# A change to a kernel

A Trainium2 kernel in raw Bass. Each change is traced through the code before it is run; then its result is given, and at the end why.

## The inputs

From the reference program:

~~~python
kernel_name = 'mk_adaln_ffn_d1_seqx_r8_5d811b'
~~~

The reference program's inputs, by name, type and shape:

~~~text
x: float32 [128, 32, 256]
itok_B_1_198: int32 [128]
L0_cond_weights: float32 [200, 32, 32]
L0_ffn_gate_w: float32 [256, 8]
L0_ffn_up_w: float32 [256, 1024]
L0_ffn_down_w: float32 [1024, 256]
L0_ffn_expert_weight: float32 [256, 256]
L0_ffn_ln_gamma: float32 [256]
L0_ffn_ln_beta: float32 [256]
~~~

## The kernel

This version passes the check below.

~~~python
from contextlib import ExitStack
import concourse.bass as bass
from concourse import mybir
P = 128
ROWS_B, C, T, D = 128, 32, 256, 32
INTER, NEXP = 1024, 8
EPS = 1e-5
Q = P // C
GROUPS = ROWS_B // Q
TILES = 4
BLOCKS = GROUPS // TILES
TOK = TILES * P
K = T // P
CH = INTER // P
EG = T + NEXP
UPB = 4
HALF = CH // 2
UP_PARTS = 2
UP_COLS = INTER // UP_PARTS
DOWN_PARTS = 4
DOWN_CH = CH // DOWN_PARTS
WARM = 26
def adaln_ffn(nc, x, cond, cond_w, gate_w, up_w, down_w, expert_w, gamma, beta, out):
    f32, f32r, i32, bf16 = mybir.dt.float32, mybir.dt.float32r, mybir.dt.int32, mybir.dt.bfloat16
    ALU, ACT = mybir.AluOpType, mybir.ActivationFunctionType
    x_rows = x.rearrange("b c t -> (b c) t").rearrange("(g p) t -> p g t", p=P)
    out_rows = out.rearrange("b c t -> (b c) t").rearrange("(g p) t -> p g t", p=P)
    up_rows = up_w.rearrange("(k p) i -> p k i", p=P)
    table = cond_w.rearrange("s c d -> s (c d)")
    ctx = ExitStack()
    with ctx:
        def sb(name, shape, dt=f32):
            return ctx.enter_context(nc.sbuf_tensor(name, shape, dt))
        def bank(name):
            return ctx.enter_context(nc.psum_tensor(name, [P, 512], f32))
        def sem(name):
            return ctx.enter_context(nc.semaphore(name))
        up_hi = sb("up_hi", [P, K, INTER], f32r)
        up_lo = sb("up_lo", [P, K, INTER], f32r)
        down_hl = sb("down_hl", [P, CH, 2, T], f32r)
        eg_hi = sb("eg_hi", [P, K, EG], f32r)
        eg_lo = sb("eg_lo", [P, K, EG], f32r)
        eg_raw = sb("eg_raw", [P, K, EG])
        gamma_b = sb("gamma_b", [P, T])
        beta_b = sb("beta_b", [P, T])
        x_sb = sb("x_sb", [P, GROUPS, T])
        wd = sb("wd", [P, GROUPS, P])
        cond_col = sb("cond_col", [P, 1], i32)
        warm = sb("warm", [P, 512], bf16)
        hid_hi = sb("hid_hi", [P, 2, K, TOK], f32r)
        hid_lo = sb("hid_lo", [P, 2, K, TOK], f32r)
        relu = sb("relu", [P, 2, TOK])
        square = sb("square", [P, 2, TOK])
        sq_hi = sb("sq_hi", [P, 2, CH, TOK], f32r)
        sq_lo = sb("sq_lo", [P, 2, CH, TOK], f32r)
        top8 = sb("top8", [P, 8])
        scale = sb("scale", [P, 2])
        moe = sb("moe", [P, 2, TILES, T])
        y_half = sb("y_half", [P, T])
        y = sb("y", [P, 2, T])
        stats = sb("stats", [P, 6])
        meanvar = sb("meanvar", [P, 2, 2])
        var_eps = sb("var_eps", [P, 2])
        minus_half = sb("minus_half", [P, 1])
        rstd = sb("rstd", [P, 2])
        result = sb("result", [P, 2, TILES, T])
        result_flat = result[:, :, :, :].rearrange("p a b t -> p (a b t)")
        up_raw = result_flat.rearrange("p (k i) -> p k i", k=K)
        down_raw = result_flat.rearrange("p (c t) -> p c t", c=CH)
        moe_flat = moe[:, :, :, :].rearrange("p a b t -> p (a b t)")
        w_first = moe_flat[0:TILES * Q, 0:C * D]
        w_all = moe_flat[:, C * D:2 * C * D]
        first_dram = nc.dram_tensor("w_first_by_batch", [TILES * Q, C * D], f32, kind="Internal").ap()
        all_dram = nc.dram_tensor("w_by_batch", [ROWS_B, C * D], f32, kind="Internal").ap()
        first_by_q = first_dram.rearrange("(g q) (c d) -> q c g d", q=Q, c=C)
        all_by_q = all_dram.rearrange("(g q) (c d) -> q c g d", q=Q, c=C)
        up_ps = [bank(f"up_ps{n}") for n in range(UPB)]
        hid_ps = bank("hid_ps")
        moe_ps = bank("moe_ps")
        down_ps = [bank(f"down_ps{n}") for n in range(2)]
        x_landed = [sem(f"x_landed{j}") for j in range(BLOCKS)]
        up_landed = [sem(f"up_landed{n}") for n in range(UP_PARTS)]
        cond_landed, down_landed, eg_landed, ln_landed = map(
            sem, ("cond_landed", "down_landed", "eg_landed", "ln_landed"))
        first_gathered, all_gathered, first_written, all_written = map(
            sem, ("first_gathered", "all_gathered", "first_written", "all_written"))
        wd_landed = [sem("wd_landed_block0"), sem("wd_landed_block1"), sem("wd_landed_rest")]
        result_moved = [sem("result_moved_even"), sem("result_moved_odd")]
        warm_ready, consts_ready = map(sem, ("warm_ready", "consts_ready"))
        wd_zeroed = [sem("wd_zeroed_block0"), sem("wd_zeroed_rest")]
        up_hi_ready, up_lo_ready, down_hi_ready, down_lo_ready, eg_hi_ready, eg_lo_ready = map(
            sem, ("up_hi_ready", "up_lo_ready", "down_hi_ready", "down_lo_ready", "eg_hi_ready", "eg_lo_ready"))
        hid_done, up_done, moe_done, down_done = map(sem, ("hid_done", "up_done", "moe_done", "down_done"))
        hid_hi_done, relu_done, sq_hi_done, moe_scaled = map(
            sem, ("hid_hi_done", "relu_done", "sq_hi_done", "moe_scaled"))
        hid_lo_done, square_done, top8_done, scale_done = map(
            sem, ("hid_lo_done", "square_done", "top8_done", "scale_done"))
        y_half_done, y_done, bn_done, stats_done, var_eps_done, centred, result_done = map(
            sem, ("y_half_done", "y_done", "bn_done", "stats_done", "var_eps_done", "centred", "result_done"))
        sq_lo_done, xb_done, rstd_done = map(sem, ("sq_lo_done", "xb_done", "rstd_done"))
        def wait(eng, s, count):
            if count > 0:
                eng.wait_ge(s, count)
        def groups(j):
            return slice(TILES * j, TILES * j + TILES)
        def up_cols(part):
            return slice(UP_COLS * part, UP_COLS * (part + 1))
        def down_chunks(part):
            return slice(DOWN_CH * part, DOWN_CH * (part + 1))
        def round_at(j):
            return (4, 6) if j == 0 else (2, 4)
        def round_bank(j, k):
            return moe_ps if j == 0 and k == 1 else hid_ps
        def last_tile(j, t):
            return j == BLOCKS - 1 and t == TILES - 1
        block = ctx.enter_context(nc.Block())
        @block.sync
        def _(sp):
            sp.dma_start(cond_col[:, :], cond.rearrange("(b o) -> b o", o=1)).then_inc(cond_landed, 16)
            sp.dma_start(x_sb[:, groups(0), :], x_rows[:, groups(0), :]).then_inc(x_landed[0], 16)
            sp.dma_start(up_raw[:, :, up_cols(0)], up_rows[:, :, up_cols(0)]).then_inc(up_landed[0], 16)
            sp.wait_ge(first_gathered, 16)
            sp.dma_start(first_dram, w_first).then_inc(first_written, 16)
            sp.dma_start(up_raw[:, :, up_cols(1)], up_rows[:, :, up_cols(1)]).then_inc(up_landed[1], 16)
            sp.wait_ge(wd_zeroed[0], 1)
            sp.wait_ge(first_written, 16)
            for q in range(Q):
                sp.dma_start(wd[C * q:C * q + C, groups(0), D * q:D * q + D], first_by_q[q]) \
                    .then_inc(wd_landed[0], 16)
            sp.dma_start(eg_raw[:, :, 0:T], expert_w.rearrange("(k p) h -> p k h", p=P)).then_inc(eg_landed, 16)
            sp.dma_start(eg_raw[:, :, T:EG], gate_w.rearrange("(k p) e -> p k e", p=P)).then_inc(eg_landed, 16)
            sp.wait_ge(all_gathered, 16)
            sp.dma_start(all_dram, w_all).then_inc(all_written, 16)
            sp.dma_start(x_sb[:, groups(1), :], x_rows[:, groups(1), :]).then_inc(x_landed[1], 16)
            sp.wait_ge(wd_zeroed[1], 1)
            sp.wait_ge(all_written, 16)
            for q in range(Q):
                sp.dma_start(wd[C * q:C * q + C, groups(1), D * q:D * q + D], all_by_q[q, :, groups(1), :]) \
                    .then_inc(wd_landed[1], 16)
            sp.wait_ge(up_lo_ready, UP_PARTS)
            sp.dma_start(down_raw[:, :, :], down_w.rearrange("(c p) h -> p c h", p=P)).then_inc(down_landed, 16)
            later = slice(2 * TILES, GROUPS)
            for q in range(Q):
                sp.dma_start(wd[C * q:C * q + C, later, D * q:D * q + D], all_by_q[q, :, later, :]) \
                    .then_inc(wd_landed[2], 16)
            sp.dma_start(beta_b[:, :], beta.rearrange("(o t) -> o t", o=1).to_broadcast([P, T])) \
                .then_inc(ln_landed, 16)
            sp.dma_start(gamma_b[:, :], gamma.rearrange("(o t) -> o t", o=1).to_broadcast([P, T])) \
                .then_inc(ln_landed, 16)
            for j in range(2, BLOCKS):
                sp.dma_start(x_sb[:, groups(j), :], x_rows[:, groups(j), :]).then_inc(x_landed[j], 16)
            for j in range(BLOCKS - 1):
                sp.wait_ge(result_done, TILES * j + TILES)
                sp.dma_start(out_rows[:, groups(j), :], result[:, j % 2, :, :]).then_inc(result_moved[j % 2], 16)
            for t in range(TILES):
                n = TILES * (BLOCKS - 1) + t
                sp.wait_ge(result_done, n + 1)
                sp.dma_start(out_rows[:, n:n + 1, :], result[:, 1, t:t + 1, :]).then_inc(result_moved[1], 16)
            sp.wait_ge(result_moved[0], 16 * (BLOCKS // 2))
            sp.wait_ge(result_moved[1], 16 * (BLOCKS // 2 - 1 + TILES))
        @block.tensor
        def _(pe):
            def conditioning(j, k):
                if k == 0:
                    pe.wait_ge(x_landed[j], 16)
                    pe.wait_ge(wd_landed[min(j, 2)], 16 * Q)
                if j > 0:
                    pe.wait_ge(hid_lo_done, K * j + k)
                for t in range(TILES):
                    g = TILES * j + t
                    mm = pe.matmul(round_bank(j, k)[:, P * t:P * t + P], x_sb[:, g, P * k:P * k + P], wd[:, g, :],
                                   start=True, stop=True)
                mm.then_inc(hid_done, 1)
            def up(j, c):
                if j == 0 and c % (CH // UP_PARTS) == 0:
                    pe.wait_ge(up_hi_ready, c // (CH // UP_PARTS) + 1)
                if c == 0:
                    pe.wait_ge(hid_hi_done, K * j + 1)
                wait(pe, square_done, CH * j + c - UPB + 1)
                dst, par = up_ps[c % UPB][:, :], j % 2
                def product(w, k, h, n):
                    return pe.matmul(dst, w[:, k, P * c:P * c + P], h[:, par, k, :], start=(n == 0),
                                     stop=(n == 3 * K - 1))
                product(up_hi, 0, hid_hi, 0)
                if j == 0 and c % (CH // UP_PARTS) == 0:
                    pe.wait_ge(up_lo_ready, c // (CH // UP_PARTS) + 1)
                product(up_lo, 0, hid_hi, 1)
                if c == 0:
                    pe.wait_ge(hid_hi_done, K * j + 2)
                product(up_hi, 1, hid_hi, 2)
                product(up_lo, 1, hid_hi, 3)
                if c == 0:
                    pe.wait_ge(hid_lo_done, K * j + 1)
                product(up_hi, 0, hid_lo, 4)
                if c == 0:
                    pe.wait_ge(hid_lo_done, K * j + 2)
                product(up_hi, 1, hid_lo, 5).then_inc(up_done, 1)
            def down(j, t, half):
                n = TILES * j + t
                if half == 0:
                    wait(pe, y_done, n - 1)
                if j == 0 and t == 0:
                    pe.wait_ge(down_hi_ready, DOWN_PARTS // 2 * (half + 1))
                    pe.wait_ge(down_lo_ready, DOWN_PARTS // 2 * (half + 1))
                if t == 0:
                    pe.wait_ge(sq_hi_done, CH * j + HALF * (half + 1))
                    pe.wait_ge(sq_lo_done, CH * j + HALF * (half + 1))
                dst, par = down_ps[t % 2], j % 2
                for c in range(HALF * half, HALF * half + HALF):
                    a_hi = sq_hi[:, par, c, P * t:P * t + P]
                    a_lo = sq_lo[:, par, c, P * t:P * t + P]
                    if last_tile(j, t):
                        pe.matmul(dst[:, 0:T], a_hi, down_hl[:, c, 0, :], start=(c == 0), stop=False)
                        pe.matmul(dst[:, 0:T], a_hi, down_hl[:, c, 1, :], start=False, stop=False)
                        mm = pe.matmul(dst[:, 0:T], a_lo, down_hl[:, c, 0, :], start=False, stop=(c == CH - 1))
                    else:
                        pe.matmul(dst[:, :], a_hi, down_hl[:, c, :, :].rearrange("p s t -> p (s t)"),
                                  start=(c == 0), stop=False)
                        mm = pe.matmul(dst[:, T:2 * T], a_lo, down_hl[:, c, 0, :], start=False, stop=(c == CH - 1))
                if half == 1:
                    mm.then_inc(down_done, 1)
            def experts(j, t):
                if j == 0 and t == 0:
                    pe.wait_ge(eg_hi_ready, 1)
                    pe.wait_ge(eg_lo_ready, 1)
                wait(pe, moe_scaled, TILES * j + t)
                dst, par = moe_ps[:, 0:EG], j % 2
                for k in range(K):
                    a_hi = hid_hi[:, par, k, P * t:P * t + P]
                    a_lo = hid_lo[:, par, k, P * t:P * t + P]
                    pe.matmul(dst, a_hi, eg_lo[:, k, :], start=(k == 0), stop=False)
                    pe.matmul(dst, a_lo, eg_hi[:, k, :], start=False, stop=False)
                    mm = pe.matmul(dst, a_hi, eg_hi[:, k, :], start=False, stop=(k == K - 1))
                mm.then_inc(moe_done, 1)
            pe.wait_ge(warm_ready, 1)
            for _ in range(WARM):
                pe.matmul(up_ps[0][:, :], warm[:, 0:P], warm[:, :], start=True, stop=True)
            conditioning(0, 0)
            conditioning(0, 1)
            for j in range(BLOCKS + 1):
                for c in range(CH):
                    if j < BLOCKS:
                        up(j, c)
                    if j > 0:
                        down(j - 1, c // 2, c % 2)
                    if j < BLOCKS and c % 2 == 1:
                        experts(j, c // 2)
                    if j + 1 < BLOCKS and c in round_at(j):
                        conditioning(j + 1, round_at(j).index(c))
        @block.scalar
        def _(act):
            def hidden(j, k):
                act.wait_ge(hid_done, K * j + k + 1)
                act.activation(hid_hi[:, j % 2, k, :], round_bank(j, k)[:, :], ACT.Copy).then_inc(hid_hi_done, 1)
            def scale_moe(j, t):
                n = TILES * j + t
                act.wait_ge(scale_done, n + 1)
                act.activation(moe[:, j % 2, t, :], moe_ps[:, 0:T], ACT.Copy, scale=scale[:, t % 2:t % 2 + 1]) \
                    .then_inc(moe_scaled, 1)
            def rectify(j, c):
                n = CH * j + c
                act.wait_ge(up_done, n + 1)
                wait(act, square_done, n - 1)
                act.activation(relu[:, c % 2, :], up_ps[c % UPB][:, :], ACT.Relu).then_inc(relu_done, 1)
                act.wait_ge(relu_done, n + 1)
                act.activation(sq_hi[:, j % 2, c, :], relu[:, c % 2, :], ACT.Square).then_inc(sq_hi_done, 1)
            def split_up(part):
                act.wait_ge(up_landed[part], 16)
                act.activation(up_hi[:, :, up_cols(part)], up_raw[:, :, up_cols(part)], ACT.Copy) \
                    .then_inc(up_hi_ready, 1)
            def split_down(part):
                if part == 0:
                    act.wait_ge(down_landed, 16)
                act.activation(down_hl[:, down_chunks(part), 0, :], down_raw[:, down_chunks(part), :], ACT.Copy) \
                    .then_inc(down_hi_ready, 1)
            split_up(0)
            split_up(1)
            act.wait_ge(eg_landed, 32)
            act.activation(eg_hi[:, :, :], eg_raw[:, :, :], ACT.Copy).then_inc(eg_hi_ready, 1)
            hidden(0, 0)
            hidden(0, 1)
            for j in range(BLOCKS):
                for c in range(CH):
                    if c % 2 == 0 and c > 0:
                        scale_moe(j, c // 2 - 1)
                    if c == 0 and j > 0:
                        scale_moe(j - 1, TILES - 1)
                    if j + 1 < BLOCKS and c - 1 in round_at(j):
                        hidden(j + 1, round_at(j).index(c - 1))
                    rectify(j, c)
                    if j == 0 and c >= CH - DOWN_PARTS:
                        split_down(c - (CH - DOWN_PARTS))
            scale_moe(BLOCKS - 1, TILES - 1)
        @block.vector
        def _(dve):
            def hidden(j, k):
                dve.wait_ge(hid_hi_done, K * j + k + 1)
                dve.tensor_tensor(hid_lo[:, j % 2, k, :], round_bank(j, k)[:, :],
                                  hid_hi[:, j % 2, k, :].bitcast(f32), ALU.subtract).then_inc(hid_lo_done, 1)
            def square_up(j, c):
                n = CH * j + c
                dve.wait_ge(relu_done, n + 1)
                wait(dve, sq_lo_done, n - 1)
                dve.scalar_tensor_tensor(square[:, c % 2, :], up_ps[c % UPB][:, :], 0.0, relu[:, c % 2, :],
                                         ALU.max, ALU.mult).then_inc(square_done, 1)
            def gate(j, t):
                n = TILES * j + t
                dve.wait_ge(moe_done, n + 1)
                dve.max(top8[:, :], moe_ps[:, T:EG]).then_inc(top8_done, 1)
                dve.wait_ge(top8_done, n + 1)
                wait(dve, moe_scaled, n - 1)
                dve.tensor_scalar(scale[:, t % 2:t % 2 + 1], top8[:, 0:1], top8[:, 1:2], None, ALU.add) \
                    .then_inc(scale_done, 1)
            def total(j, t):
                n = TILES * j + t
                dve.wait_ge(down_done, n + 1)
                dve.wait_ge(moe_scaled, n + 1)
                if j == BLOCKS - 1 and t >= 2:
                    dve.wait_ge(result_done, n - 1)
                if last_tile(j, t):
                    dve.tensor_tensor(y[:, t % 2, :], down_ps[t % 2][:, 0:T], moe[:, j % 2, t, :], ALU.add) \
                        .then_inc(y_done, 1)
                else:
                    dve.tensor_tensor(y_half[:, :], down_ps[t % 2][:, T:2 * T], moe[:, j % 2, t, :], ALU.add) \
                        .then_inc(y_half_done, 1)
                    dve.wait_ge(y_half_done, n + 1)
                    dve.tensor_tensor(y[:, t % 2, :], down_ps[t % 2][:, 0:T], y_half[:, :], ALU.add) \
                        .then_inc(y_done, 1)
                dve.wait_ge(y_done, n + 1)
                dve.bn_stats(stats[:, :], y[:, t % 2, :]).then_inc(bn_done, 1)
            def moments(j, t):
                n = TILES * j + t
                dve.wait_ge(bn_done, n + 1)
                dve.bn_aggr(meanvar[:, t % 2, :], stats[:, :]).then_inc(stats_done, 1)
                dve.wait_ge(stats_done, n + 1)
                dve.tensor_scalar(var_eps[:, t % 2:t % 2 + 1], meanvar[:, t % 2, 1:2], EPS, None, ALU.add) \
                    .then_inc(var_eps_done, 1)
                dve.scalar_tensor_tensor(y[:, t % 2, :], y[:, t % 2, :], meanvar[:, t % 2, 0:1], gamma_b[:, :],
                                         ALU.subtract, ALU.mult).then_inc(centred, 1)
            def finish(j, t):
                n = TILES * j + t
                dve.wait_ge(centred, n + 1)
                dve.wait_ge(rstd_done, n + 1)
                if t == 0:
                    dve.wait_ge(xb_done, 2 * j + 2)
                    wait(dve, result_moved[j % 2], 16 * (j // 2))
                dve.scalar_tensor_tensor(result[:, j % 2, t, :], y[:, t % 2, :], rstd[:, t % 2:t % 2 + 1],
                                         x_sb[:, TILES * j + t, :], ALU.mult, ALU.add).then_inc(result_done, 1)
            def split_up(part):
                dve.wait_ge(up_hi_ready, part + 1)
                dve.tensor_tensor(up_lo[:, :, up_cols(part)], up_raw[:, :, up_cols(part)],
                                  up_hi[:, :, up_cols(part)].bitcast(f32), ALU.subtract).then_inc(up_lo_ready, 1)
            def split_down(part):
                dve.wait_ge(down_hi_ready, part + 1)
                dve.tensor_tensor(down_hl[:, down_chunks(part), 1, :], down_raw[:, down_chunks(part), :],
                                  down_hl[:, down_chunks(part), 0, :].bitcast(f32), ALU.subtract) \
                    .then_inc(down_lo_ready, 1)
            dve.memset(warm[:, :], 1.0).then_inc(warm_ready, 1)
            dve.memset(wd[:, groups(0), :], 0.0).then_inc(wd_zeroed[0], 1)
            split_up(0)
            split_up(1)
            dve.wait_ge(eg_hi_ready, 1)
            dve.tensor_tensor(eg_lo[:, :, :], eg_raw[:, :, :], eg_hi[:, :, :].bitcast(f32), ALU.subtract) \
                .then_inc(eg_lo_ready, 1)
            hidden(0, 0)
            hidden(0, 1)
            for j in range(BLOCKS + 1):
                for c in range(CH):
                    if j + 1 < BLOCKS and c - 1 in round_at(j):
                        hidden(j + 1, round_at(j).index(c - 1))
                    if j < BLOCKS:
                        square_up(j, c)
                    if j > 0 and c % 2 == 1:
                        if j == 1 and c == 1:
                            dve.wait_ge(ln_landed, 32)
                        total(j - 1, c // 2)
                    if j < BLOCKS and c % 2 == 1:
                        gate(j, c // 2)
                    if j > 0 and c % 2 == 1:
                        moments(j - 1, c // 2)
                        if j < BLOCKS:
                            finish(j - 1, c // 2)
                        elif c > 1:
                            finish(j - 1, c // 2 - 1)
                    if j == 0 and c >= CH - DOWN_PARTS:
                        split_down(c - (CH - DOWN_PARTS))
            finish(BLOCKS - 1, TILES - 1)
        @block.gpsimd
        def _(pool):
            def split_square(j, c):
                n = CH * j + c
                pool.wait_ge(square_done, n + 1)
                pool.wait_ge(sq_hi_done, n + 1)
                pool.tensor_tensor(sq_lo[:, j % 2, c, :], square[:, c % 2, :], sq_hi[:, j % 2, c, :].bitcast(f32),
                                   ALU.subtract).then_inc(sq_lo_done, 1)
            def add_beta(j, half):
                pool.wait_ge(hid_done, K * j + K)
                if j == 0 and half == 0:
                    pool.wait_ge(ln_landed, 32)
                part = slice(TILES * j + 2 * half, TILES * j + 2 * half + 2)
                pool.tensor_tensor(x_sb[:, part, :], x_sb[:, part, :],
                                   beta_b[:, :].unsqueeze(1).to_broadcast([P, 2, T]), ALU.add).then_inc(xb_done, 1)
            def inverse_std(j, t):
                n = TILES * j + t
                pool.wait_ge(var_eps_done, n + 1)
                pool.tensor_tensor(rstd[:, t % 2:t % 2 + 1], var_eps[:, t % 2:t % 2 + 1], minus_half[:, :], ALU.pow) \
                    .then_inc(rstd_done, 1)
            pool.memset(minus_half[:, :], -0.5).then_inc(consts_ready, 1)
            pool.wait_ge(cond_landed, 16)
            pool.indirect_dma_start(
                out=w_first, out_offset=None, in_=table,
                in_offset=bass.IndirectOffsetOnAxis(ap=cond_col[0:TILES * Q, 0:1], axis=0)) \
                .then_inc(first_gathered, 16)
            pool.indirect_dma_start(
                out=w_all, out_offset=None, in_=table,
                in_offset=bass.IndirectOffsetOnAxis(ap=cond_col[:, 0:1], axis=0)).then_inc(all_gathered, 16)
            pool.memset(wd[:, TILES:GROUPS, :], 0.0).then_inc(wd_zeroed[1], 1)
            pool.wait_ge(consts_ready, 1)
            for j in range(BLOCKS + 1):
                for c in range(CH):
                    if j < BLOCKS:
                        split_square(j, c)
                    if j < BLOCKS and c in (CH - 4, CH - 2):
                        add_beta(j, (c - CH + 4) // 2)
                    if j > 0 and c % 2 == 1:
                        inverse_std(j - 1, c // 2)
_INS = ["x", "itok_B_1_198", "L0_cond_weights", "L0_ffn_gate_w", "L0_ffn_up_w", "L0_ffn_down_w",
        "L0_ffn_expert_weight", "L0_ffn_ln_gamma", "L0_ffn_ln_beta"]
_OUT = ((ROWS_B, C, T), "float32")
def kernel(**inputs):
    import numpy as _np
    import concourse.bacc as _bacc
    from concourse import mybir as _mybir
    from concourse.bass_utils import run_bass_kernel_spmd as _run
    nc = _bacc.Bacc("TRN2", target_bir_lowering=False, num_devices=1)
    arrays, args = {}, []
    for name in _INS:
        a = _np.ascontiguousarray(inputs[name])
        arrays[f"in_{name}_dram"] = a
        args.append(nc.dram_tensor(f"in_{name}_dram", a.shape, _mybir.dt.from_np(a.dtype), kind="ExternalInput").ap())
    shape, dtype = _OUT
    args.append(nc.dram_tensor("out_0_dram", shape, _mybir.dt.from_np(_np.dtype(dtype)), kind="ExternalOutput").ap())
    adaln_ffn(nc, *args)
    r = _run(nc, [arrays], core_ids=[0])
    return r.results[0]["out_0_dram"]
~~~

## The check

Each version is built for the chip and then run in the instruction-level simulator with its race detector on. The run must end, and the outputs must be finite and agree with the reference within bounds. A version can fail by a data race, a semaphore race, a deadlock, NaN or inf, wrong values, a read of memory that it has not written, or a refusal by the build. The simulator fills memory that was never written with NaN and refuses most reads of bytes that still belong to an earlier tile. The race detector takes semaphore waits and drains, with what follows from them, as order. Queue order serves between TensorE's matmuls and transposes, except in the row-tile case below; on another engine it does not order a compute instruction's write after an earlier compute instruction's read, whatever the distance. It also counts as data races, when nothing orders them, two engines on one PSUM bank and 32-partition quadrant, reads included; two matmuls from different row tiles of one tiling mode into one bank and quadrant; and two Pool instructions in which different Q7 cores both read or both write the same 16 partitions, the cores being counted from each operand's start partition. A wait on an engine's compute instruction covers its earlier compute instructions. Most reads of SBUF or PSUM bytes last written under another tensor's name are refused, padding included.

## Change 1, to the kernel above

~~~diff
--- before.py
+++ after.py
@@ -19,7 +19,10 @@
 UP_COLS = INTER // UP_PARTS
 DOWN_PARTS = 4
 DOWN_CH = CH // DOWN_PARTS
-WARM = 26
+WARM = 20
+SPLIT_DOWN_AT = [(0, 5), (0, 6), (0, 7), (1, 0)]
+PAIR = 2
+SPAN = Q * (PAIR - 1) + 1
 def adaln_ffn(nc, x, cond, cond_w, gate_w, up_w, down_w, expert_w, gamma, beta, out):
     f32, f32r, i32, bf16 = mybir.dt.float32, mybir.dt.float32r, mybir.dt.int32, mybir.dt.bfloat16
     ALU, ACT = mybir.AluOpType, mybir.ActivationFunctionType
@@ -27,6 +30,7 @@
     out_rows = out.rearrange("b c t -> (b c) t").rearrange("(g p) t -> p g t", p=P)
     up_rows = up_w.rearrange("(k p) i -> p k i", p=P)
     table = cond_w.rearrange("s c d -> s (c d)")
+    table_rows = cond_w.rearrange("s c d -> (s c) d")
     ctx = ExitStack()
     with ctx:
         def sb(name, shape, dt=f32):
@@ -46,6 +50,13 @@
         x_sb = sb("x_sb", [P, GROUPS, T])
         wd = sb("wd", [P, GROUPS, P])
         cond_col = sb("cond_col", [P, 1], i32)
+        cond_row = sb("cond_row", [1, TILES * Q], i32)
+        cond_span = sb("cond_span", [P, SPAN], i32)
+        partition = sb("partition", [P, 1], i32)
+        chan = sb("chan", [P, 1], i32)
+        rows = sb("rows", [P, PAIR], i32)
+        w_pair = sb("w_pair", [P, PAIR, D])
+        table_loaded = sb("table_loaded", [P, 1])
         warm = sb("warm", [P, 512], bf16)
         hid_hi = sb("hid_hi", [P, 2, K, TOK], f32r)
         hid_lo = sb("hid_lo", [P, 2, K, TOK], f32r)
@@ -66,13 +77,10 @@
         result = sb("result", [P, 2, TILES, T])
         result_flat = result[:, :, :, :].rearrange("p a b t -> p (a b t)")
         up_raw = result_flat.rearrange("p (k i) -> p k i", k=K)
-        down_raw = result_flat.rearrange("p (c t) -> p c t", c=CH)
+        down_raw = x_sb[:, GROUPS - CH:GROUPS, :]
         moe_flat = moe[:, :, :, :].rearrange("p a b t -> p (a b t)")
-        w_first = moe_flat[0:TILES * Q, 0:C * D]
         w_all = moe_flat[:, C * D:2 * C * D]
-        first_dram = nc.dram_tensor("w_first_by_batch", [TILES * Q, C * D], f32, kind="Internal").ap()
         all_dram = nc.dram_tensor("w_by_batch", [ROWS_B, C * D], f32, kind="Internal").ap()
-        first_by_q = first_dram.rearrange("(g q) (c d) -> q c g d", q=Q, c=C)
         all_by_q = all_dram.rearrange("(g q) (c d) -> q c g d", q=Q, c=C)
         up_ps = [bank(f"up_ps{n}") for n in range(UPB)]
         hid_ps = bank("hid_ps")
@@ -82,11 +90,14 @@
         up_landed = [sem(f"up_landed{n}") for n in range(UP_PARTS)]
         cond_landed, down_landed, eg_landed, ln_landed = map(
             sem, ("cond_landed", "down_landed", "eg_landed", "ln_landed"))
-        first_gathered, all_gathered, first_written, all_written = map(
-            sem, ("first_gathered", "all_gathered", "first_written", "all_written"))
-        wd_landed = [sem("wd_landed_block0"), sem("wd_landed_block1"), sem("wd_landed_rest")]
+        cond_row_landed, cond_pair_landed = map(sem, ("cond_row_landed", "cond_pair_landed"))
+        pair_gathered = [sem(f"pair_gathered_group{g}") for g in range(PAIR)]
+        wd_first_landed = {g: sem(f"wd_landed_group{g}") for g in range(PAIR, TILES)}
+        all_gathered, all_written = map(sem, ("all_gathered", "all_written"))
+        wd_landed = [None, sem("wd_landed_block1"), sem("wd_landed_rest")]
         result_moved = [sem("result_moved_even"), sem("result_moved_odd")]
-        warm_ready, consts_ready = map(sem, ("warm_ready", "consts_ready"))
+        warm_ready, consts_ready, partition_ready, chan_ready, rows_ready, spread_done = map(
+            sem, ("warm_ready", "consts_ready", "partition_ready", "chan_ready", "rows_ready", "spread_done"))
         wd_zeroed = [sem("wd_zeroed_block0"), sem("wd_zeroed_rest")]
         up_hi_ready, up_lo_ready, down_hi_ready, down_lo_ready, eg_hi_ready, eg_lo_ready = map(
             sem, ("up_hi_ready", "up_lo_ready", "down_hi_ready", "down_lo_ready", "eg_hi_ready", "eg_lo_ready"))
@@ -113,41 +124,49 @@
             return moe_ps if j == 0 and k == 1 else hid_ps
         def last_tile(j, t):
             return j == BLOCKS - 1 and t == TILES - 1
+        def conditions(engine, g):
+            _, values = nc.values_load_multi_w_load_instructions(
+                cond_row[0:1, Q * g:Q * g + Q], [engine],
+                skip_runtime_bounds_check_because="a condition is an index into the table by the kernel's contract")
+            return values
+        def weights_of(row):
+            return cond_w[bass.ds(row, 1), :, :].rearrange("s c d -> (s c) d")
         block = ctx.enter_context(nc.Block())
         @block.sync
         def _(sp):
-            sp.dma_start(cond_col[:, :], cond.rearrange("(b o) -> b o", o=1)).then_inc(cond_landed, 16)
+            sp.dma_start(cond_row[:, :], cond.rearrange("(o b) -> o b", o=1)[:, 0:TILES * Q]) \
+                .then_inc(cond_row_landed, 16)
             sp.dma_start(x_sb[:, groups(0), :], x_rows[:, groups(0), :]).then_inc(x_landed[0], 16)
-            sp.dma_start(up_raw[:, :, up_cols(0)], up_rows[:, :, up_cols(0)]).then_inc(up_landed[0], 16)
-            sp.wait_ge(first_gathered, 16)
-            sp.dma_start(first_dram, w_first).then_inc(first_written, 16)
+            sp.wait_ge(cond_row_landed, 16)
+            values = conditions(mybir.EngineType.SP, PAIR)
+            sp.wait_ge(wd_zeroed[0], 1)
+            for q in range(Q):
+                sp.dma_start(wd[C * q:C * q + C, PAIR, D * q:D * q + D], weights_of(values[q])) \
+                    .then_inc(wd_first_landed[PAIR], 16)
             sp.dma_start(up_raw[:, :, up_cols(1)], up_rows[:, :, up_cols(1)]).then_inc(up_landed[1], 16)
-            sp.wait_ge(wd_zeroed[0], 1)
-            sp.wait_ge(first_written, 16)
-            for q in range(Q):
-                sp.dma_start(wd[C * q:C * q + C, groups(0), D * q:D * q + D], first_by_q[q]) \
-                    .then_inc(wd_landed[0], 16)
             sp.dma_start(eg_raw[:, :, 0:T], expert_w.rearrange("(k p) h -> p k h", p=P)).then_inc(eg_landed, 16)
             sp.dma_start(eg_raw[:, :, T:EG], gate_w.rearrange("(k p) e -> p k e", p=P)).then_inc(eg_landed, 16)
+            sp.dma_start(cond_col[:, :], cond.rearrange("(b o) -> b o", o=1)).then_inc(cond_landed, 16)
+            sp.dma_start(down_raw[:, :, :], down_w.rearrange("(c p) h -> p c h", p=P)).then_inc(down_landed, 16)
+            sp.dma_start(x_sb[:, groups(1), :], x_rows[:, groups(1), :]).then_inc(x_landed[1], 16)
+            sp.dma_start(beta_b[:, :], beta.rearrange("(o t) -> o t", o=1).to_broadcast([P, T])) \
+                .then_inc(ln_landed, 16)
+            sp.dma_start(gamma_b[:, :], gamma.rearrange("(o t) -> o t", o=1).to_broadcast([P, T])) \
+                .then_inc(ln_landed, 16)
             sp.wait_ge(all_gathered, 16)
             sp.dma_start(all_dram, w_all).then_inc(all_written, 16)
-            sp.dma_start(x_sb[:, groups(1), :], x_rows[:, groups(1), :]).then_inc(x_landed[1], 16)
             sp.wait_ge(wd_zeroed[1], 1)
             sp.wait_ge(all_written, 16)
             for q in range(Q):
                 sp.dma_start(wd[C * q:C * q + C, groups(1), D * q:D * q + D], all_by_q[q, :, groups(1), :]) \
                     .then_inc(wd_landed[1], 16)
-            sp.wait_ge(up_lo_ready, UP_PARTS)
-            sp.dma_start(down_raw[:, :, :], down_w.rearrange("(c p) h -> p c h", p=P)).then_inc(down_landed, 16)
             later = slice(2 * TILES, GROUPS)
             for q in range(Q):
                 sp.dma_start(wd[C * q:C * q + C, later, D * q:D * q + D], all_by_q[q, :, later, :]) \
                     .then_inc(wd_landed[2], 16)
-            sp.dma_start(beta_b[:, :], beta.rearrange("(o t) -> o t", o=1).to_broadcast([P, T])) \
-                .then_inc(ln_landed, 16)
-            sp.dma_start(gamma_b[:, :], gamma.rearrange("(o t) -> o t", o=1).to_broadcast([P, T])) \
-                .then_inc(ln_landed, 16)
             for j in range(2, BLOCKS):
+                if TILES * (j + 1) > GROUPS - CH:
+                    sp.wait_ge(down_lo_ready, DOWN_PARTS)
                 sp.dma_start(x_sb[:, groups(j), :], x_rows[:, groups(j), :]).then_inc(x_landed[j], 16)
             for j in range(BLOCKS - 1):
                 sp.wait_ge(result_done, TILES * j + TILES)
@@ -160,41 +179,66 @@
             sp.wait_ge(result_moved[1], 16 * (BLOCKS // 2 - 1 + TILES))
         @block.tensor
         def _(pe):
+            def condition(j, k, t):
+                g = TILES * j + t
+                return pe.matmul(round_bank(j, k)[:, P * t:P * t + P], x_sb[:, g, P * k:P * k + P], wd[:, g, :],
+                                 start=True, stop=True)
+            def conditioning_first():
+                pe.wait_ge(x_landed[0], 16)
+                pe.wait_ge(spread_done, Q)
+                condition(0, 0, 0)
+                condition(0, 1, 0)
+                pe.wait_ge(wd_first_landed[2], 16 * Q)
+                condition(0, 0, 2)
+                condition(0, 1, 2)
+                pe.wait_ge(wd_first_landed[3], 16 * Q)
+                condition(0, 0, 3)
+                pe.wait_ge(spread_done, 2 * Q)
+                condition(0, 0, 1).then_inc(hid_done, 1)
+                condition(0, 1, 3)
+                condition(0, 1, 1).then_inc(hid_done, 1)
             def conditioning(j, k):
                 if k == 0:
                     pe.wait_ge(x_landed[j], 16)
                     pe.wait_ge(wd_landed[min(j, 2)], 16 * Q)
-                if j > 0:
-                    pe.wait_ge(hid_lo_done, K * j + k)
+                pe.wait_ge(hid_lo_done, K * j + k)
                 for t in range(TILES):
-                    g = TILES * j + t
-                    mm = pe.matmul(round_bank(j, k)[:, P * t:P * t + P], x_sb[:, g, P * k:P * k + P], wd[:, g, :],
-                                   start=True, stop=True)
+                    mm = condition(j, k, t)
                 mm.then_inc(hid_done, 1)
-            def up(j, c):
+            def up_product(j, c, w, k, h, n):
+                return pe.matmul(up_ps[c % UPB][:, :], w[:, k, P * c:P * c + P], h[:, j % 2, k, :], start=(n == 0),
+                                 stop=(n == 3 * K - 1))
+            def up_rounded(j, c):
                 if j == 0 and c % (CH // UP_PARTS) == 0:
                     pe.wait_ge(up_hi_ready, c // (CH // UP_PARTS) + 1)
                 if c == 0:
                     pe.wait_ge(hid_hi_done, K * j + 1)
                 wait(pe, square_done, CH * j + c - UPB + 1)
-                dst, par = up_ps[c % UPB][:, :], j % 2
-                def product(w, k, h, n):
-                    return pe.matmul(dst, w[:, k, P * c:P * c + P], h[:, par, k, :], start=(n == 0),
-                                     stop=(n == 3 * K - 1))
-                product(up_hi, 0, hid_hi, 0)
+                up_product(j, c, up_hi, 0, hid_hi, 0)
                 if j == 0 and c % (CH // UP_PARTS) == 0:
                     pe.wait_ge(up_lo_ready, c // (CH // UP_PARTS) + 1)
-                product(up_lo, 0, hid_hi, 1)
+                up_product(j, c, up_lo, 0, hid_hi, 1)
                 if c == 0:
                     pe.wait_ge(hid_hi_done, K * j + 2)
-                product(up_hi, 1, hid_hi, 2)
-                product(up_lo, 1, hid_hi, 3)
+                up_product(j, c, up_hi, 1, hid_hi, 2)
+                up_product(j, c, up_lo, 1, hid_hi, 3)
+            def up_rest(j, c):
                 if c == 0:
                     pe.wait_ge(hid_lo_done, K * j + 1)
-                product(up_hi, 0, hid_lo, 4)
+                up_product(j, c, up_hi, 0, hid_lo, 4)
                 if c == 0:
                     pe.wait_ge(hid_lo_done, K * j + 2)
-                product(up_hi, 1, hid_lo, 5).then_inc(up_done, 1)
+                up_product(j, c, up_hi, 1, hid_lo, 5).then_inc(up_done, 1)
+            def up(j, c):
+                if j == 0 and c == 0:
+                    up_rounded(j, 0)
+                    up_rounded(j, 1)
+                    up_rest(j, 0)
+                elif j == 0 and c == 1:
+                    up_rest(j, 1)
+                else:
+                    up_rounded(j, c)
+                    up_rest(j, c)
             def down(j, t, half):
                 n = TILES * j + t
                 if half == 0:
@@ -235,8 +279,7 @@
             pe.wait_ge(warm_ready, 1)
             for _ in range(WARM):
                 pe.matmul(up_ps[0][:, :], warm[:, 0:P], warm[:, :], start=True, stop=True)
-            conditioning(0, 0)
-            conditioning(0, 1)
+            conditioning_first()
             for j in range(BLOCKS + 1):
                 for c in range(CH):
                     if j < BLOCKS:
@@ -273,12 +316,22 @@
                     act.wait_ge(down_landed, 16)
                 act.activation(down_hl[:, down_chunks(part), 0, :], down_raw[:, down_chunks(part), :], ACT.Copy) \
                     .then_inc(down_hi_ready, 1)
+            act.dma_start(cond_span[:, :], bass.AP(tensor=cond.tensor, offset=0, ap=[[1, Q], [0, C], [1, SPAN]])) \
+                .then_inc(cond_pair_landed, 16)
+            act.dma_start(up_raw[:, :, up_cols(0)], up_rows[:, :, up_cols(0)]).then_inc(up_landed[0], 16)
+            act.wait_ge(consts_ready, 1)
+            act.activation(table_loaded[:, :], minus_half[:, :], ACT.Copy)
+            act.wait_ge(cond_row_landed, 16)
+            values = conditions(mybir.EngineType.Activation, PAIR + 1)
+            act.wait_ge(wd_zeroed[0], 1)
+            for q in range(Q):
+                act.dma_start(wd[C * q:C * q + C, PAIR + 1, D * q:D * q + D], weights_of(values[q])) \
+                    .then_inc(wd_first_landed[PAIR + 1], 16)
             split_up(0)
-            split_up(1)
+            hidden(0, 0)
+            hidden(0, 1)
             act.wait_ge(eg_landed, 32)
             act.activation(eg_hi[:, :, :], eg_raw[:, :, :], ACT.Copy).then_inc(eg_hi_ready, 1)
-            hidden(0, 0)
-            hidden(0, 1)
             for j in range(BLOCKS):
                 for c in range(CH):
                     if c % 2 == 0 and c > 0:
@@ -287,9 +340,11 @@
                         scale_moe(j - 1, TILES - 1)
                     if j + 1 < BLOCKS and c - 1 in round_at(j):
                         hidden(j + 1, round_at(j).index(c - 1))
+                    if j == 0 and c == 1:
+                        split_up(1)
                     rectify(j, c)
-                    if j == 0 and c >= CH - DOWN_PARTS:
-                        split_down(c - (CH - DOWN_PARTS))
+                    if (j, c) in SPLIT_DOWN_AT:
+                        split_down(SPLIT_DOWN_AT.index((j, c)))
             scale_moe(BLOCKS - 1, TILES - 1)
         @block.vector
         def _(dve):
@@ -357,13 +412,24 @@
                     .then_inc(down_lo_ready, 1)
             dve.memset(warm[:, :], 1.0).then_inc(warm_ready, 1)
             dve.memset(wd[:, groups(0), :], 0.0).then_inc(wd_zeroed[0], 1)
+            dve.wait_ge(partition_ready, 1)
+            dve.tensor_scalar(chan[:, :], partition[:, :], C - 1, None, ALU.bitwise_and).then_inc(chan_ready, 1)
+            dve.wait_ge(chan_ready, 1)
+            dve.wait_ge(cond_pair_landed, 16)
+            dve.scalar_tensor_tensor(rows[:, :], cond_span[:, 0:SPAN:Q], float(C), chan[:, :].to_broadcast([P, PAIR]),
+                                     ALU.mult, ALU.add).then_inc(rows_ready, 1)
+            dve.wait_ge(wd_zeroed[0], 1)
+            for g in range(PAIR):
+                dve.wait_ge(pair_gathered[g], 16)
+                for q in range(Q):
+                    part = slice(C * q, C * q + C)
+                    dve.tensor_copy(wd[part, g, D * q:D * q + D], w_pair[part, g, :]).then_inc(spread_done, 1)
             split_up(0)
-            split_up(1)
+            hidden(0, 0)
+            hidden(0, 1)
             dve.wait_ge(eg_hi_ready, 1)
             dve.tensor_tensor(eg_lo[:, :, :], eg_raw[:, :, :], eg_hi[:, :, :].bitcast(f32), ALU.subtract) \
                 .then_inc(eg_lo_ready, 1)
-            hidden(0, 0)
-            hidden(0, 1)
             for j in range(BLOCKS + 1):
                 for c in range(CH):
                     if j + 1 < BLOCKS and c - 1 in round_at(j):
@@ -382,8 +448,10 @@
                             finish(j - 1, c // 2)
                         elif c > 1:
                             finish(j - 1, c // 2 - 1)
-                    if j == 0 and c >= CH - DOWN_PARTS:
-                        split_down(c - (CH - DOWN_PARTS))
+                    if j == 0 and c == 1:
+                        split_up(1)
+                    if (j, c) in SPLIT_DOWN_AT:
+                        split_down(SPLIT_DOWN_AT.index((j, c)))
             finish(BLOCKS - 1, TILES - 1)
         @block.gpsimd
         def _(pool):
@@ -406,15 +474,17 @@
                 pool.tensor_tensor(rstd[:, t % 2:t % 2 + 1], var_eps[:, t % 2:t % 2 + 1], minus_half[:, :], ALU.pow) \
                     .then_inc(rstd_done, 1)
             pool.memset(minus_half[:, :], -0.5).then_inc(consts_ready, 1)
+            pool.iota(partition[:, :], pattern=[[0, 1]], base=0, channel_multiplier=1).then_inc(partition_ready, 1)
+            pool.wait_ge(rows_ready, 1)
+            for g in range(PAIR):
+                pool.indirect_dma_start(
+                    out=w_pair[:, g, :], out_offset=None, in_=table_rows,
+                    in_offset=bass.IndirectOffsetOnAxis(ap=rows[:, g:g + 1], axis=0)).then_inc(pair_gathered[g], 16)
+            pool.memset(wd[:, TILES:GROUPS, :], 0.0).then_inc(wd_zeroed[1], 1)
             pool.wait_ge(cond_landed, 16)
-            pool.indirect_dma_start(
-                out=w_first, out_offset=None, in_=table,
-                in_offset=bass.IndirectOffsetOnAxis(ap=cond_col[0:TILES * Q, 0:1], axis=0)) \
-                .then_inc(first_gathered, 16)
             pool.indirect_dma_start(
                 out=w_all, out_offset=None, in_=table,
                 in_offset=bass.IndirectOffsetOnAxis(ap=cond_col[:, 0:1], axis=0)).then_inc(all_gathered, 16)
-            pool.memset(wd[:, TILES:GROUPS, :], 0.0).then_inc(wd_zeroed[1], 1)
             pool.wait_ge(consts_ready, 1)
             for j in range(BLOCKS + 1):
                 for c in range(CH):
~~~

### Trace

**Step 1. Inventory, in diff order.**
- Constants: WARM drops to 20. SPLIT_DOWN_AT, PAIR=2 and SPAN=4·1+1=5 are new.
- `table_rows` views cond_w as [s·c, d].
- New SBUF: cond_row, cond_span, partition, chan, rows, w_pair, table_loaded.
- `down_raw` moves from result to x_sb groups 24..31. w_first and first_dram go.
- Semaphores: first_gathered, first_written and wd_landed[0] go. cond_row_landed, cond_pair_landed, pair_gathered[0..1], wd_first_landed{2,3}, partition_ready, chan_ready, rows_ready and spread_done arrive.
- Helpers `conditions` and `weights_of` use registers.
- SP: new DMA order, group 2 weights by register, and a wait before x blocks 6 and 7.
- PE: `conditioning_first`; `up` split into rounded and rest, interleaved for c=0,1.
- ACT: a DMA prologue, a dummy activation, group 3 weights; split_up(1) and split_down move.
- DVE: index arithmetic and copies into wd; the same moves.
- Pool: iota, two row gathers, then the memset and the full gather.

**Step 2. Are the indices right?** The AP `[[1, Q], [0, C], [1, SPAN]]` gives cond_span[32q+c, s] = cond[q+s]. The largest index is 3+4=7. The slice 0:5:4 takes s=0 and 4, so the columns hold cond[q] and cond[4+q]. `x_rows` puts batch 4g+q at partition 32q+c, so these are groups 0 and 1. iota gives p, and `C - 1` masks it to p&31. Thus rows[p,g] = cond·32 + c, which is the row of `(s c) d`. The values are small and exact in fp32, and both inputs and the output are int32. The mask is bitwise on int32 input and output. The source has shape [4,32,5] against a destination [128,5], with 640 elements on each side. Whether the builder accepts unequal shapes of equal count is not in the printed lines.

**Step 3. Who orders the index chain?** Pool iota increments partition_ready, and DVE waits 1. chan is waited through chan_ready. cond_span is waited through `cond_pair_landed, 16`, from one DMA. Pool waits rows_ready before both gathers. Each gather has its own semaphore, and DVE waits 16 on each before copying. No operand here is unwritten.

**Step 4. wd, groups 0..3.** DVE memsets groups 0..3 and increments wd_zeroed[0]. SP, ACT and DVE itself each wait for it before writing. For g=0, q=3 the copy goes from w_pair[96:128,0,:] to wd[96:128,0,96:128], both starting at 96. Four copies per group bring spread_done to 4 and then 8. SP writes group 2 with four DMAs adding 64, and ACT group 3 likewise. PE waits 4 before tile 0, 64 before tile 2, 64 before tile 3, and 8 before tile 1. Every tile is covered.

**Step 5. Can the register loads read early?** SP has `wait_ge(cond_row_landed, 16)` before `conditions(..., PAIR)`, which reads cond_row columns 8..11. ACT has its own wait and reads columns 12..15. cond_row holds 16 values. weights_of gives [32,32], matching each wd slice. DMAs without cast on SP and ACT are legal. The helper's keyword and its default bounds are not printed.

**Step 6. The first round in PSUM.** The order is (k0,t0),(k1,t0),(k0,t2),(k1,t2),(k0,t3),(k0,t1)+inc,(k1,t3),(k1,t1)+inc. At hid_done=1 all four tiles of hid_ps are written. The later writes go to moe_ps while ACT reads hid_ps, a different bank. At hid_done=2 moe_ps is complete. A start flag clears bits, not data, and each tile is a single matmul, so a later tile harms none.

**Step 7. Do the interleaved up groups clear each other?** up_rounded(0,0) opens up_ps[0] and up_rounded(0,1) opens up_ps[1]. The Trainium skill's PSUM page confines a clear to one bank, so both sums survive. up_rounded(0,1) uses columns 128..255 of part 0, already waited, and hid_hi k=1 after hid_hi_done 2. up_rest(0,1) follows the hid_lo waits of up_rest(0,0). up_done rises 1, 2 in order.

**Step 8. moe_ps reuse.** experts(0,0) follows hid_lo_done 2. DVE hidden(0,1) itself waited hid_hi_done 2, so both readers are finished.

**Step 9. Does moving split_up(1) lock anything?** ACT at c=1 does split_up(1) and then rectify(0,1). DVE at c=1 does square_up, gate(0,0), split_up(1). gate needs experts(0,0), which needs eg_hi and eg_lo, both before the loops. PE needs part 1 only at up(0,4), by when up_lo_ready 2 can arrive. SP issues the up part 1 and eg loads after waits only on cond_row and wd_zeroed[0]. No cycle is found.

**Step 10. up_raw against result.** The first finish(0,0) runs at j=1,c=1. ACT's reads are covered by DVE's up_hi_ready waits. DVE's own read at (0,1) precedes instructions it later waits on, such as top8_done for gate(0,1), and such a wait covers earlier ones. The write is ordered.

**Step 11. down_raw in x_sb.** The DMA fills groups 24..31 at the start. SP blocks 2..5 touch groups 8..23. For j=6, 28>24, so SP waits down_lo_ready 4. DVE's fourth part had waited down_hi_ready 4, and ACT had waited down_landed, so all readers and the first write are covered.
Parts run at (0,5),(0,6),(0,7),(1,0). PE down(0,0,0) wants 2, and down(0,0,1) wants 4. The fourth part follows rectify(1,0), fed by up(1,0), which PE issues before down(0,0,0). DVE runs it before total(0,0). This unblocks.

**Step 12. moe and w_all.** w_all is moe[:,1]. ACT first writes there in scale_moe(1,0), after hidden(1,0), which follows wd_landed[1] and hence all_written. Pool waits cond_landed before the gather, and SP issues cond_col before waiting all_gathered. Both directions close.

**Step 13. Remaining items.** The table_loaded activation reads minus_half after consts_ready and nobody reads its output. beta and gamma still total 32 before add_beta and total(0,0). wd_landed[0] is None, and `min(j, 2)` is now called only with j≥1. add_beta(0) waits hid_done 2, after PE's last read of block 0. Space grows by 360 bytes on about 196 KiB, under the roughly 208 KiB usable.

**Step 14. Weighing.** No race, cycle or wrong index was found. The riskiest access is x_sb blocks 6 and 7 over down_raw, closed by `sp.wait_ge(down_lo_ready, DOWN_PARTS)`. What remains is builder acceptance of the [4,32,5] source and the register helper, which the printed lines leave open. The forecast is a pass.

Verdict before the run: it passes the check (chance of passing: 84 in 100).

### Result

The version passed the check.

## Why change 1 passed

A near version failed with a data race:

~~~text
RaceCondition: Serialization hazard (Pool instruction with Q7 core 2 writing SBUF partitions 32-47 then Pool instruction with Q7 core 0 writing SBUF partitions 32-47): the earlier instruction is Pool instruction #5 and engine Pool is only synchronized with Pool instructions through #4 when the current instruction issues; two Q7 cores both reading, or both writing, the same 16 SBUF partitions at the same time can corrupt data and hang the Pool engine (seen on trn2 hardware). Make the Pool engine wait for the earlier instruction's completion before it issues the current one.
Earlier instruction:
[cut]
~~~

From that version to this one:

~~~diff
--- before.py
+++ after.py
@@ -53,4 +53,5 @@
         cond_row = sb("cond_row", [1, TILES * Q], i32)
         cond_span = sb("cond_span", [P, SPAN], i32)
+        partition = sb("partition", [P, 1], i32)
         chan = sb("chan", [P, 1], i32)
         rows = sb("rows", [P, PAIR], i32)
@@ -96,6 +97,6 @@
         wd_landed = [None, sem("wd_landed_block1"), sem("wd_landed_rest")]
         result_moved = [sem("result_moved_even"), sem("result_moved_odd")]
-        warm_ready, consts_ready, chan_ready, rows_ready, spread_done = map(
-            sem, ("warm_ready", "consts_ready", "chan_ready", "rows_ready", "spread_done"))
+        warm_ready, consts_ready, partition_ready, chan_ready, rows_ready, spread_done = map(
+            sem, ("warm_ready", "consts_ready", "partition_ready", "chan_ready", "rows_ready", "spread_done"))
         wd_zeroed = [sem("wd_zeroed_block0"), sem("wd_zeroed_rest")]
         up_hi_ready, up_lo_ready, down_hi_ready, down_lo_ready, eg_hi_ready, eg_lo_ready = map(
@@ -412,5 +413,7 @@
             dve.memset(warm[:, :], 1.0).then_inc(warm_ready, 1)
             dve.memset(wd[:, groups(0), :], 0.0).then_inc(wd_zeroed[0], 1)
-            dve.wait_ge(chan_ready, Q)
+            dve.wait_ge(partition_ready, 1)
+            dve.tensor_scalar(chan[:, :], partition[:, :], C - 1, None, ALU.bitwise_and).then_inc(chan_ready, 1)
+            dve.wait_ge(chan_ready, 1)
             dve.wait_ge(cond_pair_landed, 16)
             dve.scalar_tensor_tensor(rows[:, :], cond_span[:, 0:SPAN:Q], float(C), chan[:, :].to_broadcast([P, PAIR]),
@@ -472,6 +475,5 @@
                     .then_inc(rstd_done, 1)
             pool.memset(minus_half[:, :], -0.5).then_inc(consts_ready, 1)
-            for q in range(Q):
-                pool.iota(chan[C * q:C * q + C, :], pattern=[[0, 1]], base=0, channel_multiplier=1).then_inc(chan_ready, 1)
+            pool.iota(partition[:, :], pattern=[[0, 1]], base=0, channel_multiplier=1).then_inc(partition_ready, 1)
             pool.wait_ge(rows_ready, 1)
             for g in range(PAIR):
~~~

The index chain could most easily have broken at the channel number, which must be `p & 31` for `rows` to hold cond·32 + c.

The near version wrote it directly with four Pool iotas into `chan[C * q:C * q + C, :]`, starting at partitions 0, 32, 64 and 96. The message counts Pool's Q7 cores from the operand's start partition, so the iota at q=1 has core 0 writing partitions 32-47. The earlier access has core 2 writing 32-47. That is likely `pool.memset(minus_half[:, :], -0.5)`, since the q=0 iota covers only 0-31; the second header is cut. The destinations are different tensors. The rule concerns partitions, and no Pool wait stood between the two.

This version issues one `pool.iota(partition[:, :], ...)` from partition 0 over 128 partitions. Core k then writes the same 16 partitions as in the memset. The 32-channel wrap moves to DVE as `C - 1, None, ALU.bitwise_and`, ordered by `partition_ready` and then `chan_ready`. Every other Pool compute operand printed, in `split_square`, `add_beta`, `inverse_std` and the `wd` memset, also starts at partition 0.

The deciding rule comes from the message and the stated check. The message reports corruption and a hang on trn2; neither version's chip run is shown.

The trace in hindsight. The forecast was right. Steps 2 to 13 support it on order, indices and space, and a recount agrees: rows columns cond[q] and cond[4+q], spread_done 4 then 8, 64 per register-loaded group, x blocks 6 and 7 behind `down_lo_ready`, and 64+20+4+4+8+256+4 = 360 bytes. 

The gap is that no step compares the start partitions of neighbouring Pool instructions. Step 3 orders the iota for DVE but never sets it beside the memset in front of it. Step 14 therefore names another access as riskiest.

The pass settles, for the build, the doubts of steps 2 and 5: the [4,32,5] source for a [128,5] destination, and the register helper with its keyword.

To carry over. When a change adds Pool compute instructions on a slice of partitions, count the Q7 cores from each operand's start and compare them with unwaited Pool neighbours, even where the tensors differ.
